# A change to a kernel

A Trainium2 kernel in Tile for eight cores. Each change is traced through the code before it is run; then its result is given, and at the end why.

## The inputs

From the reference program:

~~~python
kernel_name = 'mk_seq_postln_d1_jaxref_r8_49287e'
~~~

The reference program's inputs, by name, type and shape, before any split over the cores:

~~~text
L0_attn_hidden_states: bfloat16 [4, 512, 256]
L0_attn_w_qkv: bfloat16 [768, 256]
L0_attn_w_o: bfloat16 [256, 256]
L0_ffn_router_w: bfloat16 [256, 16]
L0_ffn_W1: bfloat16 [16, 256, 512]
L0_ffn_W2: bfloat16 [16, 512, 256]
~~~

## The kernel

This version passes the check below.

~~~python
import concourse.bass as bass
from concourse import mybir
AF = mybir.ActivationFunctionType
OP = mybir.AluOpType
BF = mybir.dt.bfloat16
F32 = mybir.dt.float32
AX = mybir.AxisListType
NH, NE, CAP, EPS = 16, 16, 64, 1e-5
def input_shard_spec():
    return {"L0_attn_hidden_states": (("core_a", "core_b"), None, None)}
def kernel(tc, ins, outs):
    nc = tc.nc
    x = ins["L0_attn_hidden_states"]
    wqkv, wo, rw = ins["L0_attn_w_qkv"], ins["L0_attn_w_o"], ins["L0_ffn_router_w"]
    W1, W2 = ins["L0_ffn_W1"], ins["L0_ffn_W2"]
    out = outs[0]
    PS = bass.MemoryType.PSUM
    from contextlib import ExitStack
    es = ExitStack()
    cst = es.enter_context(tc.tile_pool(name="cst", bufs=1))
    big = es.enter_context(tc.tile_pool(name="big", bufs=1))
    wk = es.enter_context(tc.tile_pool(name="wk", bufs=2))
    wq_sb = big.tile([128, 6, 256], BF, name="wq_sb")
    wq_v = wqkv.rearrange("(b p) h -> p b h", p=128)
    x_sb = big.tile([128, 4, 256], BF, name="x_sb")
    msk = cst.tile([128, 2], F32, name="msk")
    w1_sb = big.tile([128, NE, 2, 512], BF, name="w1_sb")
    w2_sb = big.tile([128, NE, 4, 256], BF, name="w2_sb")
    wo_sb = big.tile([128, 2, 256], BF, name="wo_sb")
    raug = cst.tile([128, 2, 17], BF, name="raug")
    nc.sync.dma_start(out=x_sb[:], in_=x[0].rearrange("(b p) h -> p b h", p=128))
    nc.scalar.dma_start(out=wq_sb[:, 0:4], in_=wq_v[:, 0:4])
    nc.sync.dma_start(out=wq_sb[:, 4:6], in_=wq_v[:, 4:6])
    nc.sync.dma_start(out=wo_sb[:], in_=wo.rearrange("(b p) h -> p b h", p=128))
    nc.sync.dma_start(out=raug[:, :, 0:16], in_=rw.rearrange("(b p) e -> p b e", p=128))
    for e0, e1 in ((0, 4), (4, 8), (8, 12), (12, 16)):
        nc.sync.dma_start(out=w1_sb[:, e0:e1], in_=W1[e0:e1].rearrange("e (b p) f -> p e b f", p=128))
    for e0, e1 in ((0, 4), (4, 8), (8, 12), (12, 14), (14, 16)):
        nc.sync.dma_start(out=w2_sb[:, e0:e1], in_=W2[e0:e1].rearrange("e (b p) f -> p e b f", p=128))
    hv = nc.vector.partition_id() % 2
    ha = nc.scalar.partition_id() % 2
    hp_ = nc.tensor.partition_id() % 2
    nc.scalar.preload_act_table(AF.Exp)
    warm = cst.tile([128, 512], BF, name="warm")
    nc.vector.memset(warm[:], 0.0)
    par = cst.tile([128, 2], F32, name="par")
    nc.vector.memset(par[:, 0:1], 0.0)
    nc.vector.memset(par[:, 1:2], 1.0)
    nc.vector.tensor_copy(msk[:, 0:1], par[:, bass.ds(hv, 1)])
    nc.vector.tensor_copy(msk[:, 1:2], par[:, bass.ds(1 - hv, 1)])
    ident = cst.tile([128, 128], BF, name="ident")
    nc.gpsimd.memset(ident[:], 1.0)
    nc.gpsimd.affine_select(out=ident[:], in_=ident[:], compare_op=OP.is_equal, fill=0.0, base=0,
                            pattern=[[-1, 128]], channel_multiplier=1)
    hmask = cst.tile([128, 8], F32, name="hmask")
    nc.gpsimd.memset(hmask[:], 0.25)
    nc.gpsimd.affine_select(out=hmask[:], in_=hmask[:], compare_op=OP.is_ge, fill=0.0, base=0,
                            pattern=[[-16, 8]], channel_multiplier=1)
    nc.gpsimd.affine_select(out=hmask[:], in_=hmask[:], compare_op=OP.is_ge, fill=0.0, base=15,
                            pattern=[[16, 8]], channel_multiplier=-1)
    causal = cst.tile([128, 128], BF, name="causal")
    nc.gpsimd.memset(causal[:], 1.0)
    nc.gpsimd.affine_select(out=causal[:], in_=causal[:], compare_op=OP.is_ge, fill=0.0, base=0,
                            pattern=[[1, 128]], channel_multiplier=-1)
    cbias = cst.tile([128, 4, 128], BF, name="cbias")
    nc.gpsimd.memset(cbias[:], 0.0)
    nc.gpsimd.affine_select(out=cbias[:], in_=cbias[:], compare_op=OP.is_ge, fill=-1e30, base=0,
                            pattern=[[0, 4], [1, 128]], channel_multiplier=-1)
    v_sb = big.tile([128, 4, NH, 17], BF, name="v_sb")
    nc.gpsimd.memset(v_sb[:, :, :, 16:17], 1.0)
    below = cst.tile([128, 128], BF, name="below")
    nc.gpsimd.memset(below[:], 1.0)
    nc.gpsimd.affine_select(out=below[:], in_=below[:], compare_op=OP.is_gt, fill=0.0, base=0,
                            pattern=[[1, 128]], channel_multiplier=-1)
    ones = cst.tile([128, 128], BF, name="ones")
    nc.gpsimd.memset(ones[:], 1.0)
    mhalf = cst.tile([128, 1], F32, name="mhalf")
    nc.gpsimd.memset(mhalf[:], -0.5)
    eps = cst.tile([128, 1], F32, name="eps")
    nc.gpsimd.memset(eps[:], EPS)
    nc.gpsimd.memset(raug[:, :, 16:17], 1.0 / 256)
    slotno = cst.tile([128, CAP, NE], BF, name="slotno")
    nc.gpsimd.iota(slotno[:], pattern=[[1, CAP], [0, NE]], base=-256, channel_multiplier=0,
                   allow_small_or_imprecise_dtypes=True)
    wT = big.tile([128, 2, 768], BF, name="wT")
    xT = big.tile([128, 4, 2, 128], BF, name="xT")
    woM = big.tile([128, 2, 273], BF, name="woM")
    qm = big.tile([128, 2, 8, 256], BF, name="qm")
    qs = big.tile([128, 2, 256], BF, name="qs")
    kT = big.tile([128, 2, 512], BF, name="kT")
    v5 = big.tile([128, 2, NH * 17], BF, name="v5")
    csum = cst.tile([128, 16], F32, name="csum")
    at = big.tile([128, 2, 256], BF, name="at")
    atT = big.tile([128, 2, 2, 128], BF, name="atT")
    x1h = big.tile([128, 2, 256], BF, name="x1h")
    sel = big.tile([128, 2, CAP, NE], BF, name="sel")
    selw = big.tile([128, 2, CAP, NE], BF, name="selw")
    selT = big.tile([128, 2, 8, 128], BF, name="selT")
    xsT = big.tile([128, 2, NE, CAP], BF, name="xsT")
    hT = big.tile([128, NE, 4, CAP], BF, name="hT")
    y_sb = big.tile([128, 8, 256], BF, name="y_sb")
    fin = [big.tile([128, 256], BF, name=f"fin{a}") for a in range(2)]
    every = [big.tile([128, 8, 256], BF, name=f"every{a}") for a in range(2)]
    top = cst.tile([128, 2, NE], BF, name="top")
    ET = mybir.EngineType
    order = tc.manual_schedule(engines={ET.PE, ET.Activation, ET.DVE, ET.Pool, ET.SP})
    es_m = ExitStack()
    es_m.enter_context(order)
    stack = ExitStack()
    psm = es.enter_context(tc.tile_pool(name="psm", bufs=2, space=PS, reuse_waits="tile"))
    ps = stack.enter_context(tc.tile_pool(name="ps0", bufs=6, space=PS, reuse_waits="tile"))
    def bank(dt=F32, tag="b", bufs=None):
        return (psm if tag == "m" else ps).tile([128, 512 if dt == F32 else 1024], dt, name=tag, tag=tag, bufs=bufs)
    def double():
        return ps.tile([128, 1024], F32, name="sc", tag="sc", bufs=2)
    vcopy = nc.vector.tensor_copy
    acopy = nc.scalar.copy
    def busy(n, t, cols=512):
        for _ in range(n):
            nc.tensor.matmul(t[:, 0:cols], lhsT=warm[:, 0:128], rhs=warm[:, 0:cols])
    def chunks(ap):
        return ap.rearrange("p d (b c) -> p d b c", c=128)
    def transposes(tv, src, blks):
        tv = tv.rearrange("p (d b c) -> p d b c", d=2, b=len(blks))
        for i, b in enumerate(blks):
            for d in range(2):
                nc.tensor.transpose(tv[:, d, i, :], src[:, b, d * 128:(d + 1) * 128], ident[:])
        return tv
    busy(6, bank())
    tx = bank(BF)
    for b in range(4):
        for d in range(2):
            c0 = (b * 2 + d) * 128
            nc.tensor.transpose(tx[:, c0:c0 + 128], x_sb[:, b, d * 128:(d + 1) * 128], ident[:])
    tw0 = transposes(bank(BF)[:, 0:512], wq_sb, [0, 2])
    tw1 = transposes(bank(BF)[:, 0:512], wq_sb, [1, 3])
    def slot(eng, s, off):
        eng(xT[:, s].rearrange("p d c -> p (d c)"), tx[:, bass.ds(off, 256)])
    slot(vcopy, 0, hv * 256)
    slot(vcopy, 1, 768 - hv * 256)
    vcopy(chunks(wT[:])[:, :, 0:3:2], tw0)
    slot(acopy, 2, 256 - ha * 256)
    slot(acopy, 3, 512 - ha * 512)
    acopy(chunks(wT[:])[:, :, 1:4:2], tw1)
    def q_project(t):
        q = bank()
        for d in range(2):
            nc.tensor.matmul(q[:, 0:256], lhsT=wT[:, d, t * 128:(t + 1) * 128], rhs=xT[:, 0:2, d, :],
                             start=(d == 0), stop=(d == 1))
        return q
    def k_project(t, s0, n):
        k = bank()
        for d in range(2):
            nc.tensor.matmul(k[:, 0:n * 128], lhsT=wT[:, d, 256 + t * 128:256 + (t + 1) * 128],
                             rhs=xT[:, s0:s0 + n, d, :], start=(d == 0), stop=(d == 1))
        return k
    def heads(t, js, eng):
        for j in js:
            eng.tensor_scalar(out=qm[:, t, j, :], in0=qs[:, t, :], scalar1=hmask[:, j:j + 1], scalar2=None,
                              op0=OP.mult)
    KB = {"AA": 0, "BA": 0, "BB": 128, "BC": 256, "55": 384}
    VB = {"AA": 0, "BA": 0, "BB": 1, "BC": 2}
    units = [("AA", 0), ("55", 0), ("AA", 1), ("55", 1), ("BB", 0), ("BA", 0), ("BC", 0), ("BB", 1), ("BA", 1),
             ("BC", 1)]
    started = [False, False]
    scs, pts = {}, {}
    def scores(u):
        kind, t = units[u]
        if u == 0:
            h0, h1 = bank(), bank()
            scs[u] = [h0[:], h1[:]]
            halves = scs[u]
        else:
            sc = double()
            scs[u] = [sc[:]]
            halves = [sc[:, 0:512], sc[:, 512:1024]]
        q0 = 128 - hp_ * 128 if kind == "55" else 0 if kind == "AA" else 128
        for g in range(2):
            nc.tensor.matmul(halves[g], lhsT=kT[:, t, KB[kind]:KB[kind] + 128],
                             rhs=qm[:, t, 4 * g:4 * g + 4, bass.ds(q0, 128)], start=True, stop=(kind != "AA"))
            if kind == "AA":
                nc.tensor.matmul(halves[g], lhsT=ident[:], rhs=cbias[:].rearrange("p j c -> p (j c)"),
                                 start=False, stop=True)
    def expo(u):
        pt = pts[u] = wk.tile([128, 8, 128], BF, name="pt", bufs=5)
        pf = pt[:].rearrange("p j c -> p (j c)")
        n = 1024 // len(scs[u])
        for i, piece in enumerate(scs[u]):
            nc.scalar.activation(pf[:, i * n:(i + 1) * n], piece, AF.Exp)
    def mask(u, eng):
        pt = pts[u]
        eng.tensor_tensor(out=pt[:], in0=pt[:], in1=causal[:, None, :].to_broadcast([128, 8, 128]), op=OP.mult)
    def pv(u, tiles=(0, 1)):
        kind, t = units[u]
        for a in tiles:
            if kind != "55" and a != (kind[0] == "B"):
                continue
            for j in range(8):
                hh = t * 8 + j
                v = v5[:, a, hh * 17:hh * 17 + 17] if kind == "55" else v_sb[:, VB[kind], hh, :]
                nc.tensor.matmul(o_ps[a][:, hh, :], lhsT=pts[u][:, j, :], rhs=v, start=not started[a],
                                 stop=(u == 3 + 6 * a), skip_group_check=True)
                started[a] = True
    q0 = q_project(0)
    vcopy(qs[:, 0, :], q0[:, 0:256])
    ka = k_project(0, 0, 2)
    acopy(kT[:, 0, 0:256], ka[:, 0:256])
    kb = k_project(0, 2, 2)
    q1 = q_project(1)
    heads(0, range(6), nc.vector)
    heads(0, (6, 7), nc.gpsimd)
    tv = transposes(bank(BF)[:, 0:512], wq_sb, [4, 5])
    scores(0)
    acopy(kT[:, 0, 256:512], kb[:, 0:256])
    k1 = k_project(1, 0, 4)
    acopy(chunks(wT[:])[:, :, 4:6], tv)
    expo(0)
    vcopy(qs[:, 1, :], q1[:, 0:256])
    acopy(kT[:, 1, :], k1[:])
    heads(1, range(5), nc.vector)
    heads(1, (5, 6, 7), nc.gpsimd)
    vps = []
    for g in range(2):
        v_ps = bank(tag="m")
        vps.append(v_ps)
        for i in range(2):
            for d in range(2):
                nc.tensor.matmul(v_ps[:, i * 256:(i + 1) * 256], lhsT=xT[:, 2 * g + i, d, :],
                                 rhs=wT[:, d, 512:768], start=(d == 0), stop=(d == 1))
    for g in range(2):
        vcopy(v_sb[:, 2 * g:2 * g + 2, :, 0:16], vps[g][:].rearrange("p (b h c) -> p b h c", b=2, h=NH))
    stack.close()
    ps = stack.enter_context(tc.tile_pool(name="ps1", bufs=2, space=PS, reuse_waits="tile"))
    scores(1)
    expo(1)
    for i in range(2):
        nc.vector.tensor_scalar(out=v5[:, i, :], in0=v_sb[:, 3].rearrange("p h c -> p (h c)"),
                                scalar1=msk[:, i:i + 1], scalar2=None, op0=OP.mult)
    scores(2)
    expo(2)
    o_ps = [ps.tile([128, NH, 17], F32, name="o", tag="o") for i in range(2)]
    pv(0)
    scores(3)
    expo(3)
    pv(1)
    tv = transposes(bank(BF, "m")[:, 0:512], wo_sb, [0, 1])
    vcopy(chunks(woM[:, :, 0:256]), tv)
    m_ps = bank(tag="m")
    for t in range(2):
        for o in range(2):
            nc.tensor.matmul(m_ps[:, t * 17:(t + 1) * 17], lhsT=wo_sb[:, o, t * 128:(t + 1) * 128],
                             rhs=raug[:, o, :], start=(o == 0), stop=(o == 1))
    for o in range(2):
        nc.tensor.matmul(m_ps[:, 64:80], lhsT=ones[:], rhs=raug[:, o, 0:16], start=(o == 0), stop=(o == 1))
    vcopy(woM[:, :, 256:273], m_ps[:, 0:34].rearrange("p (t c) -> p t c", t=2))
    vcopy(csum[:], m_ps[:, 64:80])
    def stats(src):
        st = wk.tile([128, 6], F32, name="st")
        nc.vector.bn_stats(st[:], src)
        mv = wk.tile([128, 2], F32, name="mv")
        nc.vector.bn_aggr(mv[:], st[:])
        rstd = wk.tile([128, 1], F32, name="rstd", bufs=4)
        ve = wk.tile([128, 1], F32, name="ve")
        nc.vector.tensor_scalar_add(ve[:], mv[:, 1:2], EPS)
        nc.gpsimd.tensor_tensor(out=rstd[:], in0=ve[:], in1=mhalf[:], op=OP.pow)
        return mv, rstd
    def shift(mv, rstd):
        nb = wk.tile([128, 1], F32, name="nb", bufs=4)
        nc.vector.scalar_tensor_tensor(out=nb[:], in0=mv[:, 0:1], scalar=-1.0, in1=rstd[:], op0=OP.mult, op1=OP.mult)
        return nb
    def attn_out(a, t):
        rec = wk.tile([128, 8, 1], F32, name="rec")
        nc.vector.reciprocal(rec[:], o_ps[a][:, t * 8:t * 8 + 8, 16:17])
        nc.vector.tensor_tensor(out=at[:, a, t * 128:(t + 1) * 128].rearrange("p (h c) -> p h c", h=8),
                                in0=o_ps[a][:, t * 8:t * 8 + 8, 0:16], in1=rec[:].to_broadcast([128, 8, 16]),
                                op=OP.mult)
    def attn_turn(a, t):
        tp = bank(BF, "m")
        nc.tensor.transpose(tp[:, 0:128], at[:, a, t * 128:(t + 1) * 128], ident[:])
        vcopy(atT[:, a, t, :], tp[:, 0:128])
    def base(a):
        mm = bank(tag='m')
        blk = 3 - hp_ if a else hp_
        nc.tensor.matmul(mm[:, 0:256], lhsT=ident[:], rhs=x_sb[:, bass.ds(blk, 1), :], start=True, stop=False,
                         skip_group_check=True)
        for d in range(2):
            nc.tensor.matmul(mm[:, 256:273], lhsT=xT[:, a, d, :], rhs=raug[:, d, :], start=False, stop=False,
                             skip_group_check=True)
        return mm
    def oproj(a, t, mm):
        nc.tensor.matmul(mm[:, 0:273], lhsT=atT[:, a, t, :], rhs=woM[:, t, :], start=False, stop=(t == 1),
                         skip_group_check=True)
    def route(a, mm):
        lg = wk.tile([128, NE], F32, name="lg")
        v8 = wk.tile([128, 8], F32, name="v8")
        mv, rstd = stats(mm[:, 0:256])
        nc.vector.scalar_tensor_tensor(out=lg[:], in0=csum[:], scalar=mm[:, 272:273], in1=mm[:, 256:272],
                                       op0=OP.mult, op1=OP.subtract, reverse1=True)
        nc.vector.max(v8[:], lg[:])
        nc.vector.tensor_scalar(out=top[:, a, :], in0=lg[:], scalar1=v8[:, 1:2], scalar2=None, op0=OP.is_ge)
        g = wk.tile([128, 2], F32, name="g")
        nc.vector.tensor_tensor(out=g[:, 0:1], in0=v8[:, 0:1], in1=v8[:, 1:2], op=OP.subtract)
        return dict(lg=lg, v8=v8, rstd=rstd, mv=mv, g=g)
    def rank(a, st):
        rp = bank(tag="m")
        if a:
            nc.tensor.matmul(rp[:, 0:16], lhsT=ones[:], rhs=top[:, 0, :], start=True, stop=False)
        nc.tensor.matmul(rp[:, 0:16], lhsT=below[:], rhs=top[:, a, :], start=(a == 0), stop=True)
        rr = st["rr"] = wk.tile([128, NE], BF, name="rr")
        nc.vector.scalar_tensor_tensor(out=rr[:], in0=top[:, a, :], scalar=-256.0, in1=rp[:, 0:16],
                                       op0=OP.mult, op1=OP.add)
    def select(a, st, g):
        e = slice(g * 8, g * 8 + 8)
        nc.vector.tensor_tensor(out=sel[:, a, :, e], in0=slotno[:, :, e],
                                in1=st["rr"][:, None, e].to_broadcast([128, CAP, 8]), op=OP.is_equal)
    def normed(a, mm, st, eng):
        if eng is nc.scalar:
            nb = shift(st["mv"], st["rstd"])
            nc.scalar.activation(x1h[:, a, :], mm[:, 0:256], AF.Identity, bias=nb[:], scale=st["rstd"][:])
        else:
            nc.vector.tensor_scalar(out=x1h[:, a, :], in0=mm[:, 0:256], scalar1=st["mv"][:, 0:1],
                                    scalar2=st["rstd"][:], op0=OP.subtract, op1=OP.mult)
    def weigh(a, st):
        g, v8, lg = st["g"], st["v8"], st["lg"]
        nc.vector.tensor_tensor(out=g[:, 0:1], in0=g[:, 0:1], in1=st["rstd"][:], op=OP.mult)
        nc.scalar.activation(g[:, 0:1], g[:, 0:1], AF.Tanh, scale=0.5)
        nc.vector.tensor_scalar(out=g[:, 1:2], in0=g[:, 0:1], scalar1=-0.5, scalar2=0.5, op0=OP.mult, op1=OP.add)
        wt = wk.tile([128, NE], F32, name="wt")
        nc.vector.tensor_scalar(out=wt[:], in0=lg[:], scalar1=v8[:, 0:1], scalar2=g[:, 0:1],
                                op0=OP.is_ge, op1=OP.mult)
        wb = wk.tile([128, NE], BF, name="wb")
        nc.vector.scalar_tensor_tensor(out=wb[:], in0=top[:, a, :], scalar=g[:, 1:2], in1=wt[:],
                                       op0=OP.mult, op1=OP.add)
        nc.vector.tensor_tensor(out=selw[:, a], in0=sel[:, a], in1=wb[:, None, :].to_broadcast([128, CAP, NE]),
                                op=OP.mult)
    def turn(a, tp, eng):
        for pr in range(8):
            for i in range(2):
                nc.tensor.transpose(tp[i * 64:(i + 1) * 64, pr * 128:(pr + 1) * 128], selw[:, a, :, 2 * pr + i],
                                    ident[:])
        eng(selT[:, a].rearrange("p q t -> p (q t)"), tp[:])
    scores(4)
    attn_out(0, 0)
    pv(2)
    pv(3)
    expo(4)
    attn_out(0, 1)
    mask(4, nc.vector)
    scores(5)
    attn_turn(0, 0)
    attn_turn(0, 1)
    expo(5)
    mmA = base(0)
    oproj(0, 0, mmA)
    oproj(0, 1, mmA)
    pv(4)
    scores(6)
    expo(6)
    stA = route(0, mmA)
    pv(5)
    scores(7)
    expo(7)
    rank(0, stA)
    select(0, stA, 0)
    select(0, stA, 1)
    mask(7, nc.vector)
    normed(0, mmA, stA, nc.vector)
    pv(6)
    scores(8)
    expo(8)
    attn_out(1, 0)
    mmB = base(1)
    pv(7)
    scores(9)
    weigh(0, stA)
    expo(9)
    nc.scalar.preload_act_table(AF.Silu)
    attn_turn(1, 0)
    oproj(1, 0, mmB)
    pv(8)
    pv(9)
    attn_out(1, 1)
    attn_turn(1, 1)
    oproj(1, 1, mmB)
    stB = route(1, mmB)
    stack.close()
    ps = stack.enter_context(tc.tile_pool(name="ps2", bufs=6, space=PS, reuse_waits="tile"))
    gp = [bank() for g in range(4)]
    def gather(g, a):
        for d in range(2):
            nc.tensor.matmul(gp[2 * g + d][:], lhsT=x1h[:, a, d * 128:(d + 1) * 128],
                             rhs=sel[:, a, :, 8 * g:8 * g + 8].rearrange("p c e -> p e c"),
                             start=(a == 0), stop=(a == 1))
    gather(0, 0)
    rank(1, stB)
    gather(1, 0)
    select(1, stB, 0)
    normed(1, mmB, stB, nc.scalar)
    select(1, stB, 1)
    turn(0, bank(BF), acopy)
    for g in range(2):
        gather(g, 1)
        for d in range(2):
            (acopy if d == 0 else vcopy)(xsT[:, d, 8 * g:8 * g + 8, :].rearrange("p e c -> p (e c)"),
                                         gp[2 * g + d][:])
    weigh(1, stB)
    def up(pr):
        hp = bank()
        for i in range(2):
            e = pr * 2 + i
            for f in range(4):
                c0 = (i * 4 + f) * CAP
                for d in range(2):
                    nc.tensor.matmul(hp[:, c0:c0 + CAP], lhsT=w1_sb[:, e, d, f * 128:(f + 1) * 128],
                                     rhs=xsT[:, d, e, :], start=(d == 0), stop=(d == 1))
        nc.scalar.activation(hT[:, 2 * pr:2 * pr + 2].rearrange("p e f c -> p (e f c)"), hp[:], AF.Silu)
    def down(pr):
        yp = bank()
        for f in range(4):
            for i in range(2):
                nc.tensor.matmul(yp[i * 64:(i + 1) * 64, 0:256],
                                 lhsT=hT[:, pr * 2 + i, f, :], rhs=w2_sb[:, pr * 2 + i, f, :],
                                 start=(f == 0), stop=(f == 3), skip_group_check=True)
        (vcopy if pr % 2 else acopy)(y_sb[:, pr, :], yp[:, 0:256])
    for pr in range(8):
        up(pr)
    turn(1, bank(BF), vcopy)
    nc.scalar.preload_act_table(AF.Sqrt)
    for pr in range(8):
        down(pr)
    mvs = []
    for a in range(2):
        cp = bank()
        nc.tensor.matmul(cp[:, 0:256], lhsT=ident[:], rhs=x1h[:, a, :], start=True, stop=False)
        for pr in range(8):
            nc.tensor.matmul(cp[:, 0:256], lhsT=selT[:, a, pr, :], rhs=y_sb[:, pr, :], start=False, stop=(pr == 7))
        st = wk.tile([128, 6], F32, name="st")
        nc.vector.bn_stats(st[:], cp[:, 0:256])
        mv = wk.tile([128, 2], F32, name="mv")
        nc.vector.bn_aggr(mv[:], st[:])
        sd = wk.tile([128, 2], F32, name="sd")
        nc.scalar.activation(sd[:, 0:1], mv[:, 1:2], AF.Sqrt, bias=eps[:])
        nc.vector.reciprocal(sd[:, 1:2], sd[:, 0:1])
        nc.vector.tensor_scalar(out=fin[a][:], in0=cp[:, 0:256], scalar1=mv[:, 0:1], scalar2=sd[:, 1:2],
                                op0=OP.subtract, op1=OP.mult)
    es_m.close()
    with tc.collective(replica_groups=[list(range(8))], shared_outs=[e[:] for e in every], sems=2) as cc:
        for a in range(2):
            n = cc.remote_dma_broadcast_einops(every[a][:], fin[a][:], remote_sem=cc.sems[a], repeat="R p f -> S p R f")
        for a in range(2):
            cc.wait_inc(cc.sems[a], n, acquire=[every[a][:]])
    for a in range(2):
        ev = every[a][:].rearrange("p (b h) f -> p b h f", h=2)
        for hh in range(2):
            blk = hh if a == 0 else 3 - hh
            eng = nc.sync if hh == 0 else nc.scalar
            eng.dma_start(out=out[:, blk * 128:(blk + 1) * 128, :].rearrange("b p f -> p b f"), in_=ev[:, :, hh, :])
    stack.close()
    es.close()
~~~

## The check

Each version is built for the chip and then run in the instruction-level simulator with its race detector on. The run must end, and the outputs must be finite and agree with the reference within bounds. A version can fail by a data race, a semaphore race, a deadlock, NaN or inf, wrong values, a read of memory that it has not written, or a refusal by the build. The simulator fills memory that was never written with NaN and refuses most reads of bytes that still belong to an earlier tile. Tile gives a tile its slot at its first write; tiles of one tag take their slots in the order in which the code first writes them, while other ready work may be reordered; a deadlock over slots is found when the kernel is built. The race detector takes semaphore waits and drains, with what follows from them, as order. Queue order serves between TensorE's matmuls and transposes, except in the row-tile case below; on another engine it does not order a compute instruction's write after an earlier compute instruction's read, whatever the distance. It also counts as data races, when nothing orders them, two engines on one PSUM bank and 32-partition quadrant, reads included; two matmuls from different row tiles of one tiling mode into one bank and quadrant; and two Pool instructions in which different Q7 cores both read or both write the same 16 partitions, the cores being counted from each operand's start partition. A wait on an engine's compute instruction covers its earlier compute instructions. Most reads of SBUF or PSUM bytes last written under another tensor's name are refused, padding included.

## Change 1, to the kernel above

~~~diff
--- before.py
+++ after.py
@@ -162,7 +162,7 @@
     VB = {"AA": 0, "BA": 0, "BB": 1, "BC": 2}
     units = [("AA", 0), ("55", 0), ("AA", 1), ("55", 1), ("BB", 0), ("BA", 0), ("BC", 0), ("BB", 1), ("BA", 1),
              ("BC", 1)]
-    started = [False, False]
+    started = set()
     scs, pts = {}, {}
     def scores(u):
         kind, t = units[u]
@@ -182,7 +182,7 @@
                 nc.tensor.matmul(halves[g], lhsT=ident[:], rhs=cbias[:].rearrange("p j c -> p (j c)"),
                                  start=False, stop=True)
     def expo(u):
-        pt = pts[u] = wk.tile([128, 8, 128], BF, name="pt", bufs=5)
+        pt = pts[u] = wk.tile([128, 8, 128], BF, name="pt", bufs=6)
         pf = pt[:].rearrange("p j c -> p (j c)")
         n = 1024 // len(scs[u])
         for i, piece in enumerate(scs[u]):
@@ -195,30 +195,35 @@
         for a in tiles:
             if kind != "55" and a != (kind[0] == "B"):
                 continue
+            o = outs_ps[a, t]
             for j in range(8):
                 hh = t * 8 + j
                 v = v5[:, a, hh * 17:hh * 17 + 17] if kind == "55" else v_sb[:, VB[kind], hh, :]
-                nc.tensor.matmul(o_ps[a][:, hh, :], lhsT=pts[u][:, j, :], rhs=v, start=not started[a],
-                                 stop=(u == 3 + 6 * a), skip_group_check=True)
-                started[a] = True
+                nc.tensor.matmul(o[:, hh, :], lhsT=pts[u][:, j, :], rhs=v, start=id(o) not in started,
+                                 stop=(j == 7), skip_group_check=True)
+                started.add(id(o))
     q0 = q_project(0)
     vcopy(qs[:, 0, :], q0[:, 0:256])
+    for j in (6, 7):
+        nc.scalar.mul(qm[:, 0, j, :], q0[:, 0:256], hmask[:, j:j + 1])
     ka = k_project(0, 0, 2)
     acopy(kT[:, 0, 0:256], ka[:, 0:256])
     kb = k_project(0, 2, 2)
     q1 = q_project(1)
     heads(0, range(6), nc.vector)
-    heads(0, (6, 7), nc.gpsimd)
     tv = transposes(bank(BF)[:, 0:512], wq_sb, [4, 5])
+    k1 = k_project(1, 0, 4)
     scores(0)
     acopy(kT[:, 0, 256:512], kb[:, 0:256])
-    k1 = k_project(1, 0, 4)
-    acopy(chunks(wT[:])[:, :, 4:6], tv)
     expo(0)
     vcopy(qs[:, 1, :], q1[:, 0:256])
+    acopy(chunks(wT[:])[:, :, 4:6], tv)
+    stack.close()
+    ps = stack.enter_context(tc.tile_pool(name="ps1", bufs=2, space=PS, reuse_waits="tile"))
+    scores(1)
+    expo(1)
+    heads(1, range(8), nc.vector)
     acopy(kT[:, 1, :], k1[:])
-    heads(1, range(5), nc.vector)
-    heads(1, (5, 6, 7), nc.gpsimd)
     vps = []
     for g in range(2):
         v_ps = bank(tag="m")
@@ -227,21 +232,19 @@
             for d in range(2):
                 nc.tensor.matmul(v_ps[:, i * 256:(i + 1) * 256], lhsT=xT[:, 2 * g + i, d, :],
                                  rhs=wT[:, d, 512:768], start=(d == 0), stop=(d == 1))
+    scores(2)
+    expo(2)
     for g in range(2):
         vcopy(v_sb[:, 2 * g:2 * g + 2, :, 0:16], vps[g][:].rearrange("p (b h c) -> p b h c", b=2, h=NH))
-    stack.close()
-    ps = stack.enter_context(tc.tile_pool(name="ps1", bufs=2, space=PS, reuse_waits="tile"))
-    scores(1)
-    expo(1)
     for i in range(2):
         nc.vector.tensor_scalar(out=v5[:, i, :], in0=v_sb[:, 3].rearrange("p h c -> p (h c)"),
                                 scalar1=msk[:, i:i + 1], scalar2=None, op0=OP.mult)
-    scores(2)
-    expo(2)
-    o_ps = [ps.tile([128, NH, 17], F32, name="o", tag="o") for i in range(2)]
-    pv(0)
+    oA = ps.tile([128, NH, 17], F32, name="o", tag="o")
+    oB0 = ps.tile([128, NH, 17], F32, name="o", tag="o")
+    outs_ps = {(0, 0): oA, (0, 1): oA, (1, 0): oB0}
     scores(3)
     expo(3)
+    pv(0)
     pv(1)
     tv = transposes(bank(BF, "m")[:, 0:512], wo_sb, [0, 1])
     vcopy(chunks(woM[:, :, 0:256]), tv)
@@ -268,16 +271,18 @@
         nb = wk.tile([128, 1], F32, name="nb", bufs=4)
         nc.vector.scalar_tensor_tensor(out=nb[:], in0=mv[:, 0:1], scalar=-1.0, in1=rstd[:], op0=OP.mult, op1=OP.mult)
         return nb
-    def attn_out(a, t):
-        rec = wk.tile([128, 8, 1], F32, name="rec")
-        nc.vector.reciprocal(rec[:], o_ps[a][:, t * 8:t * 8 + 8, 16:17])
-        nc.vector.tensor_tensor(out=at[:, a, t * 128:(t + 1) * 128].rearrange("p (h c) -> p h c", h=8),
-                                in0=o_ps[a][:, t * 8:t * 8 + 8, 0:16], in1=rec[:].to_broadcast([128, 8, 16]),
+    def attn_out(a, t0, n):
+        o = outs_ps[a, t0]
+        rec = wk.tile([128, 8 * n, 1], F32, name="rec")
+        nc.vector.reciprocal(rec[:], o[:, t0 * 8:t0 * 8 + 8 * n, 16:17])
+        nc.vector.tensor_tensor(out=at[:, a, t0 * 128:(t0 + n) * 128].rearrange("p (h c) -> p h c", c=16),
+                                in0=o[:, t0 * 8:t0 * 8 + 8 * n, 0:16], in1=rec[:].to_broadcast([128, 8 * n, 16]),
                                 op=OP.mult)
-    def attn_turn(a, t):
+    def attn_turn(a, t0, n):
         tp = bank(BF, "m")
-        nc.tensor.transpose(tp[:, 0:128], at[:, a, t * 128:(t + 1) * 128], ident[:])
-        vcopy(atT[:, a, t, :], tp[:, 0:128])
+        for t in range(t0, t0 + n):
+            nc.tensor.transpose(tp[:, t * 128:(t + 1) * 128], at[:, a, t * 128:(t + 1) * 128], ident[:])
+        vcopy(atT[:, a, t0:t0 + n, :].rearrange("p t c -> p (t c)"), tp[:, t0 * 128:(t0 + n) * 128])
     def base(a):
         mm = bank(tag='m')
         blk = 3 - hp_ if a else hp_
@@ -340,47 +345,49 @@
                                     ident[:])
         eng(selT[:, a].rearrange("p q t -> p (q t)"), tp[:])
     scores(4)
-    attn_out(0, 0)
+    expo(4)
     pv(2)
-    pv(3)
-    expo(4)
-    attn_out(0, 1)
+    pv(3, (0,))
+    attn_out(0, 0, 2)
+    scores(5)
+    expo(5)
+    attn_turn(0, 0, 2)
     mask(4, nc.vector)
-    scores(5)
-    attn_turn(0, 0)
-    attn_turn(0, 1)
-    expo(5)
+    scores(6)
+    expo(6)
     mmA = base(0)
     oproj(0, 0, mmA)
     oproj(0, 1, mmA)
     pv(4)
-    scores(6)
-    expo(6)
+    pv(5)
     stA = route(0, mmA)
-    pv(5)
     scores(7)
     expo(7)
     rank(0, stA)
+    pv(6)
+    outs_ps[1, 1] = ps.tile([128, NH, 17], F32, name="o", tag="o")
     select(0, stA, 0)
     select(0, stA, 1)
     mask(7, nc.vector)
-    normed(0, mmA, stA, nc.vector)
-    pv(6)
     scores(8)
     expo(8)
-    attn_out(1, 0)
-    mmB = base(1)
+    attn_out(1, 0, 1)
+    normed(0, mmA, stA, nc.vector)
+    pv(3, (1,))
     pv(7)
     scores(9)
+    mmB = base(1)
+    attn_turn(1, 0, 1)
     weigh(0, stA)
     expo(9)
     nc.scalar.preload_act_table(AF.Silu)
-    attn_turn(1, 0)
     oproj(1, 0, mmB)
     pv(8)
+    tpA = bank(BF, "m")
     pv(9)
-    attn_out(1, 1)
-    attn_turn(1, 1)
+    attn_out(1, 1, 1)
+    turn(0, tpA, acopy)
+    attn_turn(1, 1, 1)
     oproj(1, 1, mmB)
     stB = route(1, mmB)
     stack.close()
@@ -392,12 +399,11 @@
                              rhs=sel[:, a, :, 8 * g:8 * g + 8].rearrange("p c e -> p e c"),
                              start=(a == 0), stop=(a == 1))
     gather(0, 0)
+    normed(1, mmB, stB, nc.scalar)
     rank(1, stB)
     gather(1, 0)
     select(1, stB, 0)
-    normed(1, mmB, stB, nc.scalar)
     select(1, stB, 1)
-    turn(0, bank(BF), acopy)
     for g in range(2):
         gather(g, 1)
         for d in range(2):
@@ -428,9 +434,10 @@
     nc.scalar.preload_act_table(AF.Sqrt)
     for pr in range(8):
         down(pr)
-    mvs = []
+    cps = []
     for a in range(2):
         cp = bank()
+        cps.append(cp)
         nc.tensor.matmul(cp[:, 0:256], lhsT=ident[:], rhs=x1h[:, a, :], start=True, stop=False)
         for pr in range(8):
             nc.tensor.matmul(cp[:, 0:256], lhsT=selT[:, a, pr, :], rhs=y_sb[:, pr, :], start=False, stop=(pr == 7))
@@ -441,8 +448,12 @@
         sd = wk.tile([128, 2], F32, name="sd")
         nc.scalar.activation(sd[:, 0:1], mv[:, 1:2], AF.Sqrt, bias=eps[:])
         nc.vector.reciprocal(sd[:, 1:2], sd[:, 0:1])
-        nc.vector.tensor_scalar(out=fin[a][:], in0=cp[:, 0:256], scalar1=mv[:, 0:1], scalar2=sd[:, 1:2],
-                                op0=OP.subtract, op1=OP.mult)
+        if a == 0:
+            nb = shift(mv, sd[:, 1:2])
+            nc.scalar.activation(fin[a][:], cp[:, 0:256], AF.Identity, bias=nb[:], scale=sd[:, 1:2])
+        else:
+            nc.vector.tensor_scalar(out=fin[a][:], in0=cp[:, 0:256], scalar1=mv[:, 0:1], scalar2=sd[:, 1:2],
+                                    op0=OP.subtract, op1=OP.mult)
     es_m.close()
     with tc.collective(replica_groups=[list(range(8))], shared_outs=[e[:] for e in every], sems=2) as cc:
         for a in range(2):
~~~

### Trace

1. The hunks in order.
 - `started` becomes a set of tile ids.
 - `pt` goes from 5 to 6 slots.
 - `pv` picks `outs_ps[a, t]`, with `stop=(j == 7)`.
 - `qm` heads 6 and 7 of t=0 move from Pool to two `nc.scalar.mul` reading PSUM `q0`.
 - `k1` is projected before `scores(0)`. `stack.close()` and `ps1` move up, ahead of `acopy(kT[:, 1, :], k1[:])`.
 - `heads(1, ...)` all run on Vector. `scores(1)` and `scores(2)` come earlier.
 - `oA` and `oB0` replace `o_ps`; a third "o" tile is made later.
 - `attn_out` and `attn_turn` take a count.
 - The middle sequence is reordered; `turn(0)` uses a tag "m" bank.
 - `normed(1)` precedes `rank(1)`.
 - `cps` is added, and `fin[0]` is made by an ACT Identity.

2. Start flags. `id(o)` could repeat if a tile object were freed, but `outs_ps` keeps `oA`, `oB0` and the third tile alive.
 - `oA` gets u=0, whose j=0 matmul has start=True. Units 1, 2 and 3 follow with start=False.
 - The Trainium skill's PSUM page says a first_mm clears bits over the whole bank in the written quadrants. Columns 0..7 are therefore set by u=0, and columns 8..15 find clear bits at u=2 and overwrite.
 - `oB0` gets u=1 first, then 4, 5, 6.
 - The third tile gets u=3 through `pv(3, (1,))`, then 7, 8, 9.
 Each sum has the same terms as before. `stop=(j == 7)` followed by more accumulation is harmless on the chip, because that page gives last_mm the effect of 0x0.

3. Third "o" tile. There are two slots.
 - Its first write is `pv(3, (1,))`, after `attn_out(0, 0, 2)` has read all of `oA`, so `oA`'s slot is reusable.
 - `oB0` is still read by `attn_out(1, 0, 1)`, which does not wait on the new tile.
 - Only heads 8..15 are written, and `attn_out(1, 1, 1)` reads `o[:, 8:16, ...]`. No unwritten column is read.

4. `pt` slots. Unit 3's tile is now held until `pv(3, (1,))`.
 - expo(6) needs a seventh tile; pts[0] was finished by `pv(0)`. expo(7) can take unit 1's and expo(8) unit 2's, both finished by then.
 - expo(9) may take unit 3's, read before `scores(9)` on PE, or another freed one.
 No cycle. The growth is 2048 bytes per partition on pools of roughly 150 KiB, far from the limit.

5. The ACT multiplies. `nc.scalar.mul(qm[:, 0, j, :], q0[:, 0:256], hmask[:, j:j + 1])` reads PSUM, writes SBUF bf16, and uses a [128,1] fp32 scale, which the ScalarE page allows as a pointer operand.
 - hmask entries are 0 or 0.25, so rounding before or after the multiply gives the same value.
 - Vector's `vcopy(qs[:, 0, :], ...)` reads the same bank. Tile serializes two engines on one bank of one tile, as it must for `tx`, which both engines read.
 - `hmask` is written by Pool beforehand and tracked by Tile.

6. ps0 slots, six banks. In first-write order: busy, tx, tw0, tw1, q0, ka, kb, q1, tv, k1, h0, h1.
 - At `scores(0)` the tiles not yet read are kb, q1, tv and k1: four. h0 and h1 make six.
 - The other two are free once q0 (vcopy and two muls) and ka (acopy) are read. Those reads do not wait for scores(0).
 The fit is exact, without a cycle.

7. Is `k1` harmed by the early `stack.close()`? Its only read, `acopy(kT[:, 1, :], k1[:])`, stands after the close, after `scores(1)` and after `expo(1)`.
 - A release depends on all accessors of a tile, so a ps1 tile over k1's bank must wait for that acopy.
 - If `scores(1)` fell on that bank, PE would wait for the acopy, the acopy would queue behind `expo(1)`, and `expo(1)` would wait for `scores(1)`: a cycle.
 - With slots reused in order of release, kb takes bank 0, q1 bank 1, tv bank 2, k1 bank 3, h0 bank 4, h1 bank 5. ps1's first "sc" pair would lie on banks 0 and 1, over kb and q1.
 - kb is read by the acopy before `expo(0)`, and q1 by `vcopy(qs[:, 1, :], ...)`, which depends on nothing later. If tx and tw0 swap their release, tv lies on bank 1 and its acopy still precedes `expo(1)`.
 - The second pair, banks 2 and 3, is written by `scores(2)`. That needs kT[1] from the acopy anyway.
 So no cycle on this placement. Whether the builder accepts a read of a tile whose pool has closed is not printed, and the bank placement is inferred; the risk remains open.

8. Early scores.
 - `scores(1)` needs kT[0, 384:512] and qm t=0, both produced earlier.
 - `scores(2)` needs all of `heads(1, range(8), ...)`, on Vector before the v copies.
 - The v matmuls need wT[4:6], whose acopy precedes `expo(1)`.
 - `pv(0)` follows the v copies, and `pv(1)` needs v5, whose writes come from Vector earlier. No loop between queues.

9. Tag "m", two slots, taken from a free pool. The earlier version already held mmB while two turn tiles passed through the other slot, so strict alternation cannot be the rule.
 - New order: v0, v1, tv, m_ps, tp(0), mmA, rp0, mmB, tp(1,0), tpA, tp(1,1), rp1.
 - mmA is last read by `normed(0, ...)`, before `base(1)`.
 - From then on mmB holds one slot and tp(1,0), tpA and tp(1,1) use the other in turn. tpA is first written in `turn`, after `pv(9)`, and freed by an acopy behind `expo(9)`.
 - tp(1,1) is then written and read, and `oproj(1, 1, mmB)` follows. All close.

10. Shapes. `attn_out(0, 0, 2)`: rec is [128,16,1], the output 256 columns as 16 by 16. `attn_turn(1, 1, 1)` writes and copies tp columns 128:256 into atT[:, 1, 1:2]. The "rec" tag takes the larger size. `turn(0, tpA, acopy)` needs selw[0], made by `weigh(0, stA)` earlier.

11. Tail. `shift(mv, sd[:, 1:2])` gives -mean/std and Identity computes x/std - mean/std, equal to the subtract-multiply form. nb and sd are written on Vector before ACT reads them. `cps` has no effect. `normed(1)` before `rank(1)` changes order only: x1h[1] is still written before `gather(g, 1)`.

12. Weighing. Accumulation, slots, shapes and values all close. The riskiest new access is the late read of `k1` after its pool closes; its ordering closes through the accessor-based release and through `scores(2)` needing `kT[:, 1, :]`. A build cycle there is the main residual. A pass is the likelier outcome.

Verdict before the run: it passes the check (chance of passing: 70 in 100).

### Result

The version deadlocked.

~~~text
concourse.bass_interp.DeadlockException: Deadlock detected!
Core 0, ins I-271, BassTilePoolBoundary (release boundary of pool ps0) from kernel.py::221 deadlocked waiting for instruction I-288, InstTensorCopy from kernel.py::226 to complete in instruction I-271
Core 0, ins I-271, BassTilePoolBoundary (release boundary of pool ps0) from kernel.py::221 deadlocked waiting for instruction I-942, BassTileRelease from test.py::544 to start in instruction I-271
Core 0, ins I-272, BassTilePoolBoundary (alloc boundary of pool ps1) from kernel.py::222 deadlocked waiting for instruction I-271, BassTilePoolBoundary (release boundary of pool ps0) from kernel.py::221 to start in instruction I-272
Core 0, ins I-276, InstMatmult from kernel.py::179 deadlocked waiting for instruction I-272, BassTilePoolBoundary (alloc boundary of pool ps1) from kernel.py::222 to complete in instruction I-276
Core 0, ins I-277, InstMatmult from kernel.py::179 deadlocked waiting for instruction I-272, BassTilePoolBoundary (alloc boundary of pool ps1) from kernel.py::222 to complete in instruction I-277
Core 0, ins I-277, InstMatmult from kernel.py::179 deadlocked waiting for instruction I-276, InstMatmult from kernel.py::179 to start in instruction I-277
Core 0, ins I-279, InstActivation from kernel.py::189 deadlocked waiting for instruction I-272, BassTilePoolBoundary (alloc boundary of pool ps1) from kernel.py::222 to complete in instruction I-279
Core 0, ins I-279, InstActivation from kernel.py::189 deadlocked waiting for instruction I-276, InstMatmult from kernel.py::179 to complete in instruction I-279
Core 0, ins I-279, InstActivation from kernel.py::189 deadlocked waiting for instruction I-277, InstMatmu
~~~

## Trying a fix

I-271, the release boundary of pool ps0 (line 221, the moved `stack.close()`), waits for I-288, the TensorCopy of line 226: `acopy(kT[:, 1, :], k1[:])`. I-272, the alloc boundary of ps1, waits for I-271; the matmuls I-276 and I-277 of `scores(1)` wait for I-272. The activation I-279 of `expo(1)` waits for both, and the copy stands behind it in Activation's manually fixed order. The message is cut inside I-279's waits, so that last link is likely and comes from the code. Step 7 weighed this cycle but dismissed it by bank placement; the boundary waits for the whole pool, whichever bank `k1` has. The early close set it off. A repair must put the last ps0 read ahead of `expo(1)`; moving the copy before the close keeps the early scores. The close before ps2 leaves no later read.

~~~diff
--- before.py
+++ after.py
@@ -219,4 +219,5 @@
     vcopy(qs[:, 1, :], q1[:, 0:256])
     acopy(chunks(wT[:])[:, :, 4:6], tv)
+    acopy(kT[:, 1, :], k1[:])
     stack.close()
     ps = stack.enter_context(tc.tile_pool(name="ps1", bufs=2, space=PS, reuse_waits="tile"))
@@ -224,5 +225,4 @@
     expo(1)
     heads(1, range(8), nc.vector)
-    acopy(kT[:, 1, :], k1[:])
     vps = []
     for g in range(2):
~~~

The copy needs only the `k1` matmuls, which precede `scores(0)` on TensorE, so every ps0 reader now completes without ps1 and the boundary opens. `kT[:, 1, :]` is ready earlier for `scores(2)`. No tile or byte is added. The remaining risk is a second fault that the first hid, in the three "o" tiles on two slots or the tag "m" order around `tpA`; both recount without a cycle, so a pass is likely. Chance of passing: 88 in 100.

The patched version passed the check.

The pass confirms that the deadlock is gone and no second fault shows; the patched version was not run on a chip. The patch cures the fault for the check. It gives up the change's order of `expo(1)` before the `k1` copy on Activation, but keeps the early scores. The try's "A repair must put the last ps0 read ahead of `expo(1)`" is too strict: the read only must not wait, in its engine's order or through its inputs, for work on `ps1`. Making that copy with `vcopy` at its old place, where Vector waits for no `ps1` tile, is another mend, untested.

## Why change 1 failed

The deciding rule comes from the message: closing a pool is one boundary that waits for the reads of all its tiles, and the first use of the next pool on its bytes waits for that boundary, whichever bank it gets. Before the change, `acopy(kT[:, 1, :], k1[:])` and every other read of a `ps0` tile stood ahead of `stack.close()`, so none could queue behind work on `ps1`.

On a chip. The build stops while the instructions are being ordered, so no program exists and nothing reaches a chip.

The trace in hindsight. Step 7 went wrong. It wrote down the true cycle but made it depend on "If `scores(1)` fell on that bank", then cleared it by a bank placement that it called inferred.

The code showed `k1` read after `stack.close()`, and every other `ps0` read written before it; in the earlier version all of them were.

Step 8's "No loop between queues" and step 12's "its ordering closes through the accessor-based release" are false for the same reason. That `scores(2)` needs `kT[:, 1, :]` is true, but it does not help `scores(1)`. Step 6's six slots recount correctly; the tight fit was not the fault.

The patch changes no tile and no pool, only the place of the copy, and the version then passes.

To carry over. When `stack.close()` of a pool is moved earlier, list every tile of that pool still read or written after it. If such an access stands behind work that needs a next pool on the closed pool's bytes, in its engine's fixed order or through its inputs, count it as a deadlock, whatever bank each tile gets.
